# A change to a kernel

A Trainium2 kernel in raw Bass. Each change is traced through the code before it is run; then its result is given, and at the end why.

## The inputs

From the reference program:

~~~python
kernel_name = 'mk_flamingo_gated_d1_seqx_r2_8a8de3'
~~~

The reference program's inputs, by name, type and shape:

~~~text
x: float32 [8, 224, 2048]
ctx_1024: float32 [8, 750, 512]
mask_SxS2_ff0: float32 [224, 750]
g_xattn: float32 [1]
g_ffn: float32 [1]
L0_ffn_Wq: float32 [64, 2048]
L0_ffn_Wr: float32 [48, 64]
L0_ffn_aux_keys: float32 [512, 64]
L0_ffn_aux_values: float32 [512, 2048]
L0_ffn_Wvd: float32 [128, 2048]
L0_ffn_Wvu: float32 [2048, 128]
L0_ffn_Wu1: float32 [512, 2048]
L0_ffn_bu1: float32 [512]
L0_ffn_Wu2: float32 [1, 512]
L0_ffn_bu2: float32 [1]
L0_ffn_gate_w1: float32 []
L0_ffn_gate_bias: float32 []
L0_ffn_log_rel: float32 [512]
~~~

## The kernel

This version passes the check below. Parts that the changes do not touch are left out, as marked.

~~~python
from contextlib import ExitStack
import concourse.bass as bass
from concourse import mybir
ALU = mybir.AluOpType
ACT = mybir.ActivationFunctionType
AX = mybir.AxisListType
F32 = mybir.dt.float32
BF16 = mybir.dt.bfloat16
BATCH, SEQ, HID = 8, 224, 2048
CTX, CDIM = 750, 512
HEADS, KV = 32, 8
REP = HEADS // KV
D = HID // HEADS
GW = REP * D
TOP = 128
REST = SEQ - TOP
QUAD = TOP // REP
NB = REST // QUAD
NCH = 6
CW = 768
LAST = CTX - 5 * 128
MAIN = 512
MID = CTX - MAIN
GROUPS = BATCH * KV
PAIRS = GROUPS // 2
UNITS = REP + NB
NU = GROUPS * UNITS
EPS = 1e-5
BOT, RDIM, NSLOT, TOPK, VB, F1 = 64, 48, 512, 8, 128, HID // 4
KC = HID // 128
# ... lines 31 to 34 left out
STAGE_SLOTS = 3
LATE_STATS = {1: (4, 5), 2: (6, 7), 3: (8, 9), 4: (10, 11), 5: (12, 13)}
EARLY = 3
EARLY_AT = GROUPS - 1 - 4 * EARLY
LOG_STEP = 6
WVU_PIECES = range(4, 8)
FINISH = {8: (0, 1), 9: (2, 3), 10: (4, 5), 11: (6, 7), 12: (8, 9), 13: (10,), 14: (11, 12, 13)}
GATES = (range(0, 7), range(7, 9), range(9, 10), range(10, 11), range(11, 12), range(12, 13))
# ... lines 43 to 57 stand in the diff
        def sb(name, shape, dt=F32):
            return ctx.enter_context(nc.sbuf_tensor(name, shape, dt))
        def pb(name, shape):
            return ctx.enter_context(nc.psum_tensor(name, shape, F32))
        def sem(name):
            return ctx.enter_context(nc.semaphore(name))
# ... lines 64 to 68 left out
        gathered = sb("gathered", [QUAD, NB, REP, 6])
# ... lines 70 to 80 left out
        ln_scale = sb("ln_scale", [128, 1 + NB])
        ln_bias = sb("ln_bias", [128, 1 + NB])
# ... lines 83 to 115 left out
        def carve(phase, shape, dt=F32):
            words = 1
            for n in shape[1:]:
                words *= n
            words = words * (2 if dt == BF16 else 4) // 4
            at = used[phase]
            used[phase] = at + words
            assert used[phase] <= (KEEP if phase == "keep" else KEEP + SHARED), (phase, used[phase])
            ap = arena[0:shape[0], at:at + words]
            ap = ap.bitcast(BF16) if dt == BF16 else ap
            if len(shape) == 3:
                ap = ap.rearrange("p (a b) -> p a b", a=shape[1])
            elif len(shape) == 4:
                ap = ap.rearrange("p (a b c) -> p a b c", a=shape[1], b=shape[2])
            elif len(shape) == 5:
                ap = ap.rearrange("p (a b c d) -> p a b c d", a=shape[1], b=shape[2], c=shape[3])
            return ap
        xa = carve("keep", [128, BATCH, HID])
        w1_raw = carve("keep", [128, KC, F1])
        w1_lo = carve("keep", [128, KC, F1], BF16)
        wq_cat = carve("keep", [128, KC, 2 * BOT], BF16)
        keys_raw = carve("keep", [128, NSLOT])
        rk_aug = carve("keep", [128, NSLOT])
        wq_at = used["keep"]
        wq_raw = carve("keep", [128, KC, BOT])
# ... lines 141 to 143 left out
        mask_sb = carve("attention", [128, 1 + NB, CTX])
        s_sb = carve("attention", [128, RING, CW])
        p_sb = carve("attention", [128, RING, CW])
        p_lo = carve("attention", [128, RING, CW], BF16)
# ... lines 148 to 158 stand in the diff
        h_lo = carve("ffn", [128, 4, 4, 128], BF16)
        stage_at = used["ffn"] + 3 * HID
        x2b = carve("ffn", [128, B_TILES, HID])
        slots = arena[:, stage_at:stage_at + STAGE_SLOTS * (2 * NSLOT + 2 * VB)].rearrange("p (s n) -> p s n", s=STAGE_SLOTS)
        av_stage = slots[:, :, 0:2 * NSLOT].rearrange("p s (k n) -> p s k n", k=2)
        wvd_stage = slots[:, :, 2 * NSLOT:2 * NSLOT + 2 * VB].rearrange("p s (k n) -> p s k n", k=2)
        v2 = carve("ffn", [128, 4, VB])
        b1_rows = carve("ffn", [128, F1])
        w2_rows = carve("ffn", [128, F1])
        w_rows = carve("ffn", [128, NSLOT])
        w_t = carve("ffn", [128, 4, 128])
        z_cat = carve("ffn", [128, TILES, 2, 128], BF16)
        carve("ffn", [128, 264])
        q_aug = carve("ffn", [128, 128])
        q_cat = carve("ffn", [128, 128], BF16)
        rel_rows = carve("ffn", [128, NSLOT])
        q_tmp = carve("ffn", [128, BOT])
        q_rows = carve("ffn", [128, BOT])
        g_rows = carve("ffn", [128, F1])
        wvu = carve("ffn", [128, HID])
        psum = pb("psum", [128, 8, 512])
        flat_ps = psum[:, :, :].rearrange("p b n -> p (b n)")
# ... lines 181 to 190 stand in the diff
            return range(0, 4) if n % 2 == 0 else range(2, NCH)
        def mid_chunks(n):
            return range(4, NCH) if n % 2 == 0 else range(0, 2)
        consts_set = sem("consts_set")
# ... lines 195 to 220 left out
        rest_normed = sem("rest_normed")
        rest_first = sem("rest_first")
        top_second = sem("top_second")
# ... lines 224 to 236 stand in the diff
        turned = sem("turned")
        evac_a = sem("evac_a")
        evac_v = sem("evac_v")
# ... lines 240 to 312 left out
        def place(k):
            window, m = divmod(k, UNITS)
            return window, m
# ... lines 316 to 329 stand in the diff
            else:
                eng.wait_ge(evac_a, evacs_before(n + 1, False))
        def rows_of(t):
            return xa[:, t, :] if t < BATCH else x2b[:, t - BATCH, :]
# ... lines 334 to 341 left out
        TAIL = FINISH[TILES]
        TAIL_SEQ = (7, 0, 1, 3, 4, 5, 2, 7, 0, 1, 3, 4)
        TAIL_BANKS = {(u, n): TAIL_SEQ[4 * i + n] for i, u in enumerate(TAIL) for n in range(4)}
        def tail_user(u, n):
            at = 4 * TAIL.index(u) + n
            users = [k for k in range(at) if TAIL_SEQ[k] == TAIL_SEQ[at]]
# ... lines 348 to 350 left out
        FIRST = -2 * UNITS
        TO_CLOSE = 2
        @block.sync
        def _(sp):
            def load_rest(b):
                sp.dma_start(xb[:, b % 3], x_rest[b]).then_inc(rest_loaded[b % 3], 16)
            def load_top(b):
                sp.dma_start(xa[:, b, :], x_top[b]).then_inc(top_loaded[b], 16)
            def load_k(g):
                for part in range(2):
                    sp.dma_start(k_raw[D * part:D * part + D, g % 2, :], k_t[g]).then_inc(k_loaded[g % 2], 16)
# ... lines 362 to 371 left out
            def spill_rest(b):
                sp.wait_ge(x_added, KV * (b + 1))
                for r in range(REP):
                    for j in range(NB):
                        at = b * REST + j * QUAD
                        sp.dma_start(spill[at:at + QUAD].rearrange("i (g r d) -> i g r d", g=KV, r=REP)[:, :, r, :],
                                     xb[QUAD * r:QUAD * r + QUAD, b % 3, j].rearrange("i (g d) -> i g d", g=KV)).then_inc(spilled[b % 3], 16)
# ... lines 379 to 391 left out
            for dst, src in ((wr_t[:, :], wr), (wr_rows[:, :], wr_rows_in), (scal, scalars), (keys_raw[0:BOT, :], keys_t), (keys_raw[BOT:128, :], keys_t)):
                sp.dma_start(dst[:], src).then_inc(small_loaded, 16)
            sp.wait_ge(pads_set, 1)
            sp.dma_start(rk_aug[BOT:BOT + 1, :], log_rel).then_inc(rel_loaded, 16)
            for window in range(GROUPS):
                b, g = window // KV, window % KV
                if window + 2 < GROUPS:
                    sp.wait_ge(v_split, window + 1)
                    load_v(window + 2)
                    sp.wait_ge(scored, UNITS * (window + 1))
# ... lines 402 to 410 left out
                if g == 2 and b + 2 < BATCH:
                    if b >= 1:
                        sp.wait_ge(spilled[(b + 2) % 3], 16 * REP * NB * ((b - 1) // 3 + 1))
                    load_rest(b + 2)
            def load_piece(i):
                slot = i % STAGE_SLOTS
                sp.dma_start(av_stage[:, slot], av_t[i]).then_inc(v2_loaded[slot], 16)
                sp.dma_start(wvd_stage[:, slot], wvd_t[i]).then_inc(v2_loaded[slot], 16)
            for b in (BATCH - 2, BATCH - 3):
                sp.wait_ge(spilled[b % 3], 16 * REP * NB * (b // 3 + 1))
            sp.dma_start(wvu, wvu_t).then_inc(wvu_loaded, 16)
            sp.wait_ge(scored, NU)
# ... lines 423 to 428 left out
            sp.wait_ge(spilled[(BATCH - 1) % 3], 16 * REP * NB * ((BATCH - 1) // 3 + 1))
# ... lines 430 to 445 left out
        def _(pool):
# ... lines 447 to 459 left out
            for q in range(REP):
                pool.wait_ge(quad_set, q + 1)
                pool.affine_select(out=quad[:, :].rearrange("p (r i) -> p r i", r=REP), in_=quad[:, :].rearrange("p (r i) -> p r i", r=REP),
                                   compare_op=ALU.not_equal, fill=1.0 / REP, base=-QUAD * q, pattern=[[0, REP], [-1, QUAD]],
                                   channel_multiplier=1).then_inc(quad_set, 1)
            def root(i, cols):
# ... lines 466 to 469 left out
                else:
                    pool.wait_ge(rest_spread, 16 * REP * (i - 1))
                    pool.wait_ge(top_merged, i)
                pool.tensor_scalar(ln_ve[:, cols], ln_mv[:, cols, 1], EPS, float(D), ALU.add, ALU.mult).then_inc(ln_ve_done, 1)
            def factors(i, cols):
# ... lines 475 to 480 left out
                if i >= 3:
                    pool.wait_ge(rest_normed, NB * (i - 2))
                pool.tensor_tensor(ln_scale[:, cols], ln_ve[:, cols], ln_half[:, cols], ALU.pow).then_inc(ln_scale_done, 1)
                pool.wait_ge(ln_scale_done, 2 * i + 1)
# ... lines 485 to 496 stand in the diff
                ins.then_inc(small_step, 1)
                pool.wait_ge(small_step, steps[0])
            def root2(first, last):
                cols = slice(first, last)
                pool.wait_ge(mv2_done, last)
                small(pool.tensor_tensor(ga[:, cols], mv_all[:, cols, 1], eps_col[:, cols], ALU.add))
                pool.tensor_tensor(rstd_all[:, cols], ga[:, cols], half_col[:, cols], ALU.pow).then_inc(rstd2_done, last - first)
            whole = slice(0, 1 + NB)
# ... lines 505 to 518 stand in the diff
                if 0 <= n < NU:
# ... lines 520 to 528 stand in the diff
                    pool.tensor_tensor(v_lo[:, g % 2], v_raw[:, g % 2], v_hi[:, g % 2, :, 0:D],
                                       ALU.subtract).then_inc(v_split, 1)
                if m == 2 and window == -1:
                    pool.tensor_scalar(xn_top[:, 1, :], xa[:, 0, 2 * GW:4 * GW], ln_scale[:, 0:1], ln_bias[:, 0:1],
                                       ALU.mult, ALU.add).then_inc(top_second, 1)
                if m == 0 and window >= 0 and window % KV == 3 and window // KV + 1 < BATCH:
                    root(window // KV + 2, whole)
                if m == 1 and window >= 0 and window % KV == 3 and window // KV + 1 < BATCH:
                    factors(window // KV + 2, whole)
                if m == 0 and 4 <= window < 4 + KC:
                    i = window - 4
                    pool.wait_ge(w1_loaded[i // 4], 16)
                    pool.tensor_tensor(w1_lo[:, i, :], w1_raw[:, i, :], high(w1_raw[:, i, :]), ALU.subtract).then_inc(w1_split, 1)
                if window == GROUPS - 2 and m == 4:
                    root2(0, EARLY)
                if m == 0 and 20 <= window < 22:
                    i = window - 20
                    pool.wait_ge(wq_hi_done, 1)
                    pool.tensor_tensor(wq_cat[:, 8 * i:8 * i + 8, BOT:2 * BOT], wq_raw[:, 8 * i:8 * i + 8, :], wq_cat[:, 8 * i:8 * i + 8, 0:BOT],
                                       ALU.subtract).then_inc(wq_split, 1)
            pool.wait_ge(keys_hi_done, 1)
            pool.wait_ge(rk_summed, 1)
            pool.tensor_scalar(keys_raw, keys_raw, float(BOT) ** -0.5, None, ALU.mult).then_inc(keys_split, 1)
            pool.wait_ge(keys_split, 1)
            pool.tensor_tensor(keys_lo[:, :], keys_raw, keys_hi[:, :], ALU.subtract).then_inc(keys_split, 1)
            for t in range(EARLY, TILES):
                root2(t, t + 1)
                if t in WVU_PIECES:
                    n = t - WVU_PIECES[0]
                    cols = slice(512 * n, 512 * n + 512)
# ... lines 559 to 561 left out
                    pool.tensor_tensor(wvu_lo[:, cols], wvu[:, cols], high(wvu[:, cols]), ALU.subtract).then_inc(wvu_split, 1)
            pool.wait_ge(rstd2_done, TILES)
            small(pool.tensor_tensor(ga[:, :], rstd_all[:, :], rstd_all[:, :], ALU.mult))
            pool.tensor_tensor(log_var[:, :], ga[:, :], mv_all[:, :, 1], ALU.mult).then_inc(log_in_done, 1)
# ... lines 566 to 570 left out
            pool.tensor_tensor(base_bias[:, :], gb[:, :], minus_one[:, :], ALU.mult).then_inc(base_ready, 1)
# ... lines 572 to 581 left out
            for tiles in GATES:
                cols = slice(tiles[0], tiles[-1] + 1)
# ... lines 584 to 589 left out
                small(pool.tensor_scalar(ga[:, cols], gb[:, cols], scal_neg[:, 1:2], scal_neg[:, 2:3], ALU.mult, ALU.add))
                sigmoid(cols)
                small(pool.tensor_scalar(gb[:, cols], ga[:, cols], EARLY_EXIT, None, ALU.is_ge))
                small(pool.tensor_tensor(aux_scale[:, cols], ga[:, cols], gb[:, cols], ALU.mult))
                pool.wait_ge(weighed, tiles[-1] + 1)
                small(pool.tensor_tensor(gb[:, cols], wsum_all[:, cols], minus_one[:, cols], ALU.pow))
                small(pool.tensor_tensor(ga[:, cols], gb[:, cols], aux_scale[:, cols], ALU.mult))
                pool.tensor_scalar(aux_scale[:, cols], ga[:, cols], tanh_gf[:, 0:1], None, ALU.mult).then_inc(gate_ready, len(tiles))
# ... lines 598 to 601 left out
            pool.tensor_scalar(last_col[:, 7:8], ga[:, u:u + 1], tanh_gf[:, 0:1], None, ALU.mult).then_inc(factor_ready, 1)
        @block.scalar
        def _(act):
# ... lines 605 to 607 left out
            def norm_top(pair):
                b, at = pair // 4, pair % 4 * 2 * GW
                act.wait_ge(ln_done, b + 2 if b else 1)
                act.activation(xn_top[:, pair % 2, :], xa[:, b, at:at + 2 * GW], ACT.Identity, bias=ln_bias[:, 0:1],
# ... lines 612 to 634 stand in the diff
                if 0 <= n < NU and not evac_on_dve(n):
                    act.wait_ge(turned, n + 1)
                    act.activation(p_sb[:, n % RING, :], flat_ps[:, turned_at(n):turned_at(n) + CW], ACT.Copy).then_inc(evac_a, 1)
                n = k + 4
                if 0 <= n < NU:
                    act.wait_ge(maxed, n + 1)
                    act.activation(s_sb[:, n % RING, 0:CTX], s_sb[:, n % RING, 0:CTX], ACT.Exp, bias=neg_max[:, n % 4, :],
                                   scale=-1.0).then_inc(exped, 1)
                g = window + 1
                if m == 0 and 0 <= g < GROUPS:
                    act.wait_ge(v_loaded[g % 2], 16 * (g // 2 + 1))
                    if g >= 2:
                        act.wait_ge(valued, UNITS * (g - 1))
                    else:
                        act.wait_ge(v_ones_set, 1)
                    act.activation(v_hi[:, g % 2, :, 0:D], v_raw[:, g % 2], ACT.Copy).then_inc(v_hi_done, 1)
                pair = window // 2 + 1
# ... lines 652 to 658 stand in the diff
                        norm_top(4 * (window // KV) + 1 + window % KV)
                    elif later < BATCH and window % KV == 3:
                        norm_top(4 * later)
                    elif later < BATCH and window % KV in (4, 5, 6):
# ... lines 663 to 665 left out
                if window == 2 and m == 2:
                    act.wait_ge(small_loaded, 80)
                    act.activation(tanh_gf[:, :], scal[:, 0:1], ACT.Tanh).then_inc(gf_tanh, 1)
                    act.activation(keys_hi[:, :], keys_raw, ACT.Copy, scale=float(BOT) ** -0.5).then_inc(keys_hi_done, 1)
                if window == 3 and m == 2:
                    act.wait_ge(weights_loaded, 16)
                    act.activation(wq_cat[:, :, 0:BOT], wq_raw, ACT.Copy).then_inc(wq_hi_done, 1)
                if k in (NU - 4, NU - 3):
                    round_h(0, k - (NU - 4))
            def base(u):
                act.wait_ge(base_ready, 1)
                act.activation(rows_of(u), rows_of(u), ACT.Identity, bias=base_bias[:, u:u + 1],
                               scale=base_scale[:, u:u + 1]).then_inc(base_done, 1)
            def query_lo(t):
# ... lines 680 to 682 left out
                act.activation(q_tmp, psum[:, 3, BOT:2 * BOT], ACT.Copy).then_inc(q_half, 1)
# ... lines 684 to 686 left out
            def query_hi(t):
# ... lines 688 to 690 left out
                act.activation(q_cat[0:BOT, :], q_aug[0:BOT, :], ACT.Copy).then_inc(q_cat_hi, 1)
# ... lines 692 to 694 left out
            def weigh(t):
                act.wait_ge(selected, t + 1)
                act.activation(w_rows, w_rows, ACT.Exp, bias=neg_top[:, :], scale=-1.0, accum_out=wsum_all[:, t:t + 1]).then_inc(weighed, 1)
            def copy_w(t):
                act.wait_ge(w_turned, t + 1)
                act.activation(w_t, psum[:, 6, :].rearrange("p (m n) -> p m n", m=4), ACT.Copy).then_inc(w_t_ready, 1)
            def round_z(t):
                act.wait_ge(z_summed, t + 1)
                act.activation(z_cat[:, t, 0, :], psum[:, 6, 0:128], ACT.Copy).then_inc(z_ready, 1)
# ... lines 704 to 706 left out
            act.wait_ge(spilled[(BATCH - 3) % 3], 16 * REP * NB * ((BATCH - 3) // 3 + 1))
            act.activation(g_rows[0:RDIM, :], psum[0:RDIM, 5, :], ACT.Copy, scale=float(RDIM) ** -0.5).then_inc(rk_ready, 1)
            round_h(1, 0)
            act.wait_ge(route_summed, 1)
            act.activation(rk_aug[0:BOT, :], psum[0:BOT, 4, :], ACT.Copy).then_inc(tables_ready, 1)
# ... lines 712 to 715 left out
            for t in range(1, TILES):
                if t + 1 <= TILES:
                    round_h(t, 3)
                if t == 1:
                    act.wait_ge(v2_piece, KC // 2)
                    act.activation(v2, psum[:, 6, :].rearrange("p (m n) -> p m n", m=4), ACT.Copy).then_inc(v2_ready, 1)
# ... lines 722 to 726 left out
                if t == LOG_STEP:
                    act.wait_ge(log_in_done, 1)
                    act.activation(log_var[:, :], log_var[:, :], ACT.Ln, bias=1.0).then_inc(log_var_done, 1)
# ... lines 730 to 737 left out
                if t == 1:
                    act.wait_ge(spilled[(BATCH - 1) % 3], 16 * REP * NB * ((BATCH - 1) // 3 + 1))
# ... lines 740 to 748 left out
            act.activation(last_col[:, 0:1], learned[:, TILES - 1:TILES], ACT.Exp, bias=scal_neg[:, 3:4], scale=-1.0).then_inc(last_exped, 1)
            round_z(TILES - 1)
            act.wait_ge(last_clipped, 1)
            act.activation(last_col[:, 4:5], last_col[:, 3:4], ACT.Exp, bias=scal_neg[:, 2:3], scale=scal_neg[:, 1:2]).then_inc(last_exped, 1)
# ... lines 753 to 757 left out
        def _(pe):
            pe.wait_ge(ident_ready, 1)
            def turn_first(i):
                pe.wait_ge(top_normed, 1)
# ... lines 762 to 768 stand in the diff
                if pair == 1:
                    pe.wait_ge(top_second, 1)
                else:
                    pe.wait_ge(top_normed, pair)
                if pair >= 4:
# ... lines 774 to 780 stand in the diff
            def turn_rows(pair, turns, bank):
                at = pair % 4 * 2 * D
                for i, turn in enumerate(turns):
                    if turn < 2:
                        src = xn_top[:, pair % 2, turn * 128:turn * 128 + 128]
                    elif turn < 2 + NB:
                        src = xn_rest[:, turn - 2, at:at + 2 * D]
                    else:
# ... lines 789 to 826 stand in the diff
                    pe.wait_ge(pads_zero, 1)
                if n >= 2:
                    evac_wait(pe, n - 2)
                for c in main_chunks(n):
                    at = turned_at(n) + c * 128
                    pe.transpose(flat_ps[:, at:at + 128], s_sb[:, n % RING, c * 128:(c + 1) * 128], ident[:, :])
            def turn_mid(n):
                if n >= 1:
                    evac_wait(pe, n - 1)
                for c in mid_chunks(n):
                    at = turned_at(n) + c * 128
                    mm = pe.transpose(flat_ps[:, at:at + 128], s_sb[:, n % RING, c * 128:(c + 1) * 128], ident[:, :])
                mm.then_inc(turned, 1)
            def value(n):
                g, m = n // UNITS, n % UNITS
                u = g % 2
                if m == 0:
# ... lines 844 to 850 stand in the diff
                for c in range(NCH):
                    rows = chunk_rows(c)
                    hi = high(p_sb[0:rows, n % RING, c * 128:(c + 1) * 128])
                    pe.matmul(o, hi, v_hi[0:rows, u, c, :], start=(c == 0), stop=False, skip_group_check=True)
                    pe.matmul(o[:, 0:D], hi, v_lo[0:rows, u, c, :], start=False, stop=False, skip_group_check=True)
                pe.wait_ge(p_split, n + 1)
                for c in range(NCH):
                    rows = chunk_rows(c)
                    lo = p_lo[0:rows, n % RING, c * 128:(c + 1) * 128]
                    mm = pe.matmul(o, lo, v_hi[0:rows, u, c, :], start=False, stop=(c == NCH - 1), skip_group_check=True)
                mm.then_inc(valued, 1)
            def turn_h(t, j):
                pe.wait_ge(h_staged, 4 * t + j + 1)
                if t == 0 and j == 0:
                    pe.wait_ge(maxed, NU)
                if t >= 1 or j >= 2:
                    pe.wait_ge(h_split, 4 * t + j - 1)
                for k in range(4):
                    mm = pe.transpose(psum[:, j % 2, k * 128:(k + 1) * 128], h_rows[:, j % 2, k * 128:(k + 1) * 128], ident[:, :])
                mm.then_inc(h_turned, 1)
            def sum_wide(t, j, halves=range(2)):
# ... lines 872 to 877 left out
                for kk in range(2 * halves[0], 2 * halves[-1] + 2):
                    k = 4 * j + kk
                    for n, (h, w) in enumerate(((h_hi, high(w1_raw[:, k, :])), (h_hi, w1_lo[:, k, :]), (h_lo, high(w1_raw[:, k, :])))):
                        mm = pe.matmul(psum[:, 2, :], h[:, j, kk, :], w, start=(k == 0 and n == 0), stop=(k == KC - 1 and n == 2))
                if 1 in halves:
                    mm.then_inc(w1_quarter, 1)
            def sum_query(t, j):
                pe.wait_ge(h_split, 4 * t + j + 1)
                if t == 0 and j == 0:
                    pe.wait_ge(wq_split, 2)
                    pe.wait_ge(evac_a, evacs_before(NU, False))
                if j == 0 and t >= 1:
                    pe.wait_ge(q_ready, t)
                for kk in range(4):
                    k = 4 * j + kk
                    pe.matmul(psum[:, 3, 0:2 * BOT], h_hi[:, j, kk, :], wq_cat[:, k, :], start=(k == 0), stop=False, skip_group_check=True)
                    mm = pe.matmul(psum[:, 3, 0:BOT], h_lo[:, j, kk, :], wq_cat[:, k, 0:BOT], start=False, stop=(k == KC - 1),
                                   skip_group_check=True)
                mm.then_inc(query_quarter, 1)
            turn_first(0)
            pe.wait_ge(quad_set, 1 + REP)
            pe.wait_ge(own_merged, 1)
# ... lines 900 to 919 stand in the diff
                    turn_q(window)
                if k in (-3, -2):
                    turn_first(k + 4)
            def sum_v2(pieces):
                for i in pieces:
                    pe.wait_ge(v2_loaded[i % STAGE_SLOTS], 32 * (1 + i // STAGE_SLOTS))
                    for kk in range(2):
                        for m in range(4):
                            mm = pe.matmul(psum[:, 6, m * 128:(m + 1) * 128], av_stage[:, i % STAGE_SLOTS, kk, m * 128:(m + 1) * 128],
                                           wvd_stage[:, i % STAGE_SLOTS, kk, :], start=(i == 0 and kk == 0 and m == 0),
                                           stop=(i == KC // 2 - 1 and kk == 1), skip_group_check=True)
                    mm.then_inc(v2_piece, 1)
            def aux_part(t, i):
                part = finish_part(t, i)
                if part is None:
                    return
                u, n = part
# ... lines 937 to 941 left out
                bank = TAIL_BANKS.get((u, n), 7)
# ... lines 943 to 955 left out
                cols = slice(512 * n, 512 * n + 512)
                for first, (z, w) in enumerate(((0, high(wvu[:, cols])), (0, wvu_lo[:, cols]), (1, high(wvu[:, cols])))):
                    mm = pe.matmul(aux_ps(u, n), z_cat[:, u, z, :], w, start=(first == 0), stop=(first == 2))
                mm.then_inc(aux_summed, 1)
            def turn_w(t):
# ... lines 961 to 965 left out
                for m in range(4):
                    mm = pe.transpose(psum[:, 6, m * 128:(m + 1) * 128], w_rows[:, m * 128:(m + 1) * 128], ident[:, :])
                mm.then_inc(w_turned, 1)
            def sum_z(t):
                pe.wait_ge(w_t_ready, t + 1)
                for m in range(4):
                    mm = pe.matmul(psum[:, 6, 0:128], v2[:, m, :], w_t[:, m, :], start=(m == 0), stop=(m == 3))
                mm.then_inc(z_summed, 1)
# ... lines 974 to 999 left out
            pe.wait_ge(x_added, GROUPS)
# ... lines 1001 to 1056 left out
        def _(dve):
            dve.memset(s_sb[:, :, CTX:CW], 0.0).then_inc(pads_zero, 1)
            dve.memset(v_hi[:, :, :, :], 1.0).then_inc(v_ones_set, 1)
            dve.memset(rk_aug[:, :], 0.0).then_inc(pads_set, 1)
            def top_stats(b, c):
                if c == 0:
                    dve.wait_ge(top_loaded[b], 16)
                ins = dve.bn_stats(stats_top[:, c, :], xa[:, b, 512 * c:512 * c + 512])
                if c == 3:
                    ins.then_inc(top_summed, 1)
            def rest_stats(b, j):
                if j == 0:
                    dve.wait_ge(rest_loaded[b % 3], 16 * (b // 3 + 1))
                ins = dve.bn_stats(stats_rest[:, j, :], xb[:, b % 3, j, :])
# ... lines 1071 to 1073 left out
                dve.wait_ge(top_summed, b + 1)
                dve.bn_aggr(ln_mv[:, 0, :], stats_top[:, :, :]).then_inc(top_merged, 1)
            def merge_rest(b):
                dve.wait_ge(rest_gathered, 16 * REP * b)
# ... lines 1078 to 1095 stand in the diff
            for j in range(NB):
                rest_stats(0, j)
            dve.wait_ge(rest_summed, 1)
# ... lines 1099 to 1105 stand in the diff
            dve.tensor_tensor(own_sq[:, :], own_dev[:, :], own_dev[:, :], ALU.mult).then_inc(own_step, 1)
            dve.wait_ge(own_step, 2)
            dve.tensor_tensor(own_sum[:, :], own_sq[:, :], own_mv[:, :, 1], ALU.add).then_inc(own_step, 1)
            dve.tensor_copy(ln_mv[:, 1:1 + NB, 0], psum[:, 5, 0:NB])
# ... lines 1110 to 1113 left out
            def add_part(g, units):
                b, slot = g // KV, g % KV
                o = mix_ps[:, g % 2, 0:UNITS * (D + 1)].rearrange("p (m e) -> p m e", m=UNITS)
                if units[0] == 0:
                    dve.wait_ge(valued, UNITS * (g + 1))
                    inverse = mix_ps[:, g % 2, 512 - UNITS:512]
                    dve.reciprocal(inverse, o[:, :, D]).then_inc(den_done, 1)
                    dve.wait_ge(den_done, 2 * g + 1)
                    dve.tensor_scalar(r_den[:, :], inverse, tanh_gx[:, 0:1], None, ALU.mult).then_inc(den_done, 1)
# ... lines 1123 to 1129 stand in the diff
                if units[-1] == UNITS - 1:
                    ins.then_inc(x_added, 1)
            def stats_of(t):
                if t >= BATCH:
# ... lines 1134 to 1146 left out
            def stage_h(t, j):
                rows = rows_of(t)
# ... lines 1149 to 1152 left out
                dve.tensor_scalar(h_rows[:, j % 2, :], rows[:, 512 * j:512 * j + 512], mv_all[:, t, 0:1], rstd_all[:, t:t + 1],
                                  ALU.subtract, ALU.mult).then_inc(h_staged, 1)
            def next_stats(window, m):
# ... lines 1156 to 1160 left out
                b, at = divmod(window + 5, KV)
                b += 1
                if m == 2 and window >= 3 and b < BATCH and at < NB:
                    rest_stats(b, at)
                elif m == 2 and window >= 3 and b < BATCH and at < NB + 4:
                    top_stats(b, at - NB)
            def split_h(t, j):
                dve.wait_ge(h_hi_done, 4 * t + j + 1)
                dve.tensor_tensor(h_lo[:, j], psum[:, j % 2, :].rearrange("p (k n) -> p k n", k=4), h_hi[:, j],
                                  ALU.subtract).then_inc(h_split, 1)
            for k in range(FIRST, NU + TO_CLOSE):
                window, m = place(k)
                n = k + 4
# ... lines 1174 to 1180 stand in the diff
                n = k + 2
                if 0 <= n < NU and evac_on_dve(n):
                    dve.wait_ge(turned, n + 1)
                    dve.tensor_copy(p_sb[:, n % RING, :], flat_ps[:, turned_at(n):turned_at(n) + CW]).then_inc(evac_v, 1)
                if m == 0 and window >= 1:
                    add_part(window - 1, range(0, 3))
                if m == 1 and window >= 1:
                    add_part(window - 1, range(3, UNITS))
                pair = window // 2 + 1
# ... lines 1190 to 1203 stand in the diff
                    if window % KV == 2 and m == 2:
                        merge_top(b)
                        merge_rest(b)
                if m == 2 and EARLY_AT <= window < EARLY_AT + 4 * EARLY:
                    u, c = divmod(window - EARLY_AT, 4)
# ... lines 1209 to 1215 left out
                if k == NU - 5:
                    stage_h(0, 0)
                    stage_h(0, 1)
                if k in (NU - 3, NU - 2):
                    split_h(0, k - (NU - 3))
                    stage_h(0, k - (NU - 3) + 2)
            dve.wait_ge(x_added, GROUPS)
            for b in range(BATCH - 3, BATCH - 1):
                dve.wait_ge(spilled[b % 3], 16 * REP * NB * (b // 3 + 1))
# ... lines 1225 to 1227 left out
            def dot(t):
                dve.wait_ge(gelu_done, t + 1)
                dve.tensor_tensor_reduce(g_rows, g_rows, w2_rows, 1.0, 0.0, ALU.mult, ALU.add, learned[:, t:t + 1]).then_inc(dotted, 1)
            def select(t, between=None):
# ... lines 1232 to 1245 left out
                dve.scalar_tensor_tensor(w_rows, w_rows, -1.0e30, rel_rows, ALU.mult, ALU.add).then_inc(logits_done, 1)
                dve.wait_ge(logits_done, t + 1)
                dve.tensor_tensor_reduce(w_rows, psum[:, 5, :], w_rows, -1.0, 3.4e38, ALU.add, ALU.min, neg_top[:, :]).then_inc(selected, 1)
            def preact(t):
# ... lines 1250 to 1254 left out
                dve.tensor_tensor(g_rows, psum[:, 2, :], b1_rows, ALU.add).then_inc(preact_done, 1)
            def join_query(t):
# ... lines 1257 to 1259 left out
                dve.tensor_tensor(q_rows, psum[:, 3, 0:BOT], q_tmp, ALU.add).then_inc(q_joined, 1)
# ... lines 1261 to 1265 left out
            def split_query(t):
                dve.wait_ge(q_cat_hi, t + 1)
                dve.tensor_tensor(q_cat[BOT:128, :], q_aug[0:BOT, :], q_cat[0:BOT, :], ALU.subtract).then_inc(q_cat_done, 1)
            def finish(t, i):
                part = finish_part(t, i)
# ... lines 1271 to 1278 left out
                rows = rows_of(u)[:, 512 * n:512 * n + 512]
                dve.scalar_tensor_tensor(rows, aux_ps(u, n), aux_scale[:, u:u + 1], rows, ALU.mult, ALU.add).then_inc(y_added, 1)
            def split_z(t):
                dve.wait_ge(z_ready, t + 1)
                dve.tensor_tensor(z_cat[:, t, 1, :], psum[:, 6, 0:128], z_cat[:, t, 0, :], ALU.subtract).then_inc(z_split, 1)
# ... lines 1284 to 1308 left out
            for t in range(1, TILES):
# ... lines 1310 to 1332 left out
                if t == LOG_STEP:
                    dve.wait_ge(log_var_done, 1)
                    dve.tensor_reduce(log_sum[:, :], log_var[:, :], AX.X, ALU.add).then_inc(log_summed, 1)
# ... lines 1336 to 1348 left out
                if t == LOG_STEP:
                    dve.wait_ge(mean_summed, 1)
                    dve.tensor_scalar(log_mean[:, :], psum[:, 7, 0:1], 1.0 / ROWS, 1e-6, ALU.mult, ALU.add).then_inc(mean_scaled, 1)
# ... lines 1352 to 1354 left out
            done = [0]
            def last(ins):
                done[0] += 1
                ins.then_inc(last_step, 1)
                dve.wait_ge(last_step, done[0])
# ... lines 1360 to 1384 left out
def kernel(**inputs):
# ... lines 1386 to 1391 left out
    c, xs, mk = a["ctx_1024"], a["x"], a["mask_SxS2_ff0"]
# ... lines 1393 to 1431 left out
~~~

## The check

Each version is built for the chip and then run in the instruction-level simulator with its race detector on. The run must end, and the outputs must be finite and agree with the reference within bounds. A version can fail by a data race, a semaphore race, a deadlock, NaN or inf, wrong values, a read of memory that it has not written, or a refusal by the build. The simulator fills memory that was never written with NaN and refuses most reads of bytes that still belong to an earlier tile.

## Change 1, to the kernel above

~~~diff
--- before.py
+++ after.py
@@ -43,15 +43,16 @@
 ONE_EXP_CAP = 80.0
 EULER = 2.718281828459045
 RING = 3
+DVE_EVACS = (1, 7)
 def high(ap):
     return ap.bitcast(BF16)[..., 1::2]
 def chunk_rows(c):
     return LAST if c == NCH - 1 else 128
 def evac_on_dve(n):
-    return False
+    return n % (2 * UNITS) in DVE_EVACS
 def evacs_before(n, on_dve):
-    whole, part = divmod(n, UNITS)
-    return sum(whole + (1 if m < part else 0) for m in range(UNITS) if evac_on_dve(m) == on_dve)
+    whole, part = divmod(n, 2 * UNITS)
+    return sum(whole + (1 if m < part else 0) for m in range(2 * UNITS) if evac_on_dve(m) == on_dve)
 def flamingo_block(nc, x_top, x_rest, k_t, v_rows, mask, g_x, av_t, wvd_t, w1_t, wq_t, wr, wr_rows_in, keys_t, log_rel, rel, b1, w2, wvu_t,
                    scalars, spill, out):
     with ExitStack() as ctx:
@@ -148,11 +149,11 @@
         xn_top = carve("attention", [128, 2, 2 * GW])
         xn_rest = carve("attention", [128, NB, KV * D])
         k_raw = carve("attention", [128, 2, CTX])
-        k_lo = carve("attention", [128, 2, CTX], BF16)
+        carve("attention", [128, CTX])
         v_raw = carve("attention", [128, 2, NCH, D])
         v_hi = carve("attention", [128, 2, NCH, D + 1], BF16)
         v_lo = carve("attention", [128, 2, NCH, D], BF16)
-        q_t = carve("attention", [128, 2, 2, UNITS, 128], BF16)
+        q_t = carve("attention", [128, 2, UNITS, 128])
         xb = carve("attention", [128, 3, NB, KV * D])
         h_rows = carve("ffn", [128, 2, 512])
         h_hi = carve("ffn", [128, 4, 4, 128], BF16)
@@ -181,10 +182,7 @@
         mix_ps = psum[:, 6:8, :]
         def score_at(n):
             return 0 if n % 2 == 0 else 2 * 512 - MID
-        def score_cols(n, main):
-            if n % 2 == 0:
-                return slice(0, MAIN) if main else slice(MAIN, CTX)
-            return slice(MID, CTX) if main else slice(0, MID)
+        SCORE_STEPS = ((slice(512, 750), slice(238, 476)), (slice(0, 274), slice(476, 750)), (slice(274, 512), slice(0, 238)))
         def turned_at(n):
             return 3 * 512 + n % 2 * CW
         def main_chunks(n):
@@ -224,13 +222,12 @@
         spilled = [sem(f"spilled{i}") for i in range(3)]
         k_loaded = [sem("k_loaded0"), sem("k_loaded1")]
         v_loaded = [sem("v_loaded0"), sem("v_loaded1")]
-        k_split = sem("k_split")
         v_hi_done = sem("v_hi_done")
         v_split = sem("v_split")
         q_turned = sem("q_turned")
-        q_hi_done = sem("q_hi_done")
-        q_hi_own = sem("q_hi_own")
-        q_split = sem("q_split")
+        q_first = sem("q_first")
+        q_copied = sem("q_copied")
+        middle_written = sem("middle_written")
         scored = sem("scored")
         maxed = sem("maxed")
         exped = sem("exped")
@@ -316,14 +313,14 @@
         def turned_slot(n):
             u, m = n // UNITS % 2, n % UNITS
             if m < REP:
-                return m % 2, (0 if u == 0 else 5) + m // 2
-            return u, 2 + (m - REP)
+                return (0 if u == 0 else 5) + m // 2
+            return 2 + (m - REP)
+        def crossed(cols):
+            return cols.rearrange("p (q a d) -> p q a d", a=2, d=D)
         def turn_range(window):
             return range(0, 4) if window % 2 == 0 else range(4, 7)
         FIRST_TURNS = (range(0, 2), range(2, 5), range(5, 7))
         FIRST_BANK = (1, 0, 1)
-        def queries_before(pair):
-            return 4 * pair + 2 if pair else 0
         def evac_wait(eng, n):
             if evac_on_dve(n):
                 eng.wait_ge(evac_v, evacs_before(n + 1, True))
@@ -485,12 +482,6 @@
                 pool.tensor_tensor(ln_neg[:, cols], ln_mv[:, cols, 0], ln_scale[:, cols], ALU.mult).then_inc(ln_scale_done, 1)
                 pool.wait_ge(ln_scale_done, 2 * i + 2)
                 pool.tensor_tensor(ln_bias[:, cols], ln_neg[:, cols], ln_minus[:, cols], ALU.mult).then_inc(ln_done, 1)
-            def split_k(g):
-                pool.wait_ge(k_loaded[g % 2], 32 * (g // 2 + 1))
-                if g >= 2:
-                    pool.wait_ge(scored, UNITS * (g - 1))
-                pool.tensor_tensor(k_lo[:, g % 2, :], k_raw[:, g % 2, :], high(k_raw[:, g % 2, :]),
-                                   ALU.subtract).then_inc(k_split, 1)
             steps = [0]
             def small(ins):
                 steps[0] += 1
@@ -505,14 +496,18 @@
             top_col, rest_cols = slice(0, 1), slice(1, 1 + NB)
             root(0, top_col)
             factors(0, top_col)
-            split_k(0)
             root(1, rest_cols)
             factors(1, rest_cols)
             pool.wait_ge(ln_done, 2)
             for cols, done in ((slice(0, 2 * D), rest_first), (slice(2 * D, KV * D), rest_widened)):
                 for j in range(NB):
-                    pool.tensor_scalar(xn_rest[:, j, cols], xb[:, 0, j, cols], ln_scale[:, 1 + j:2 + j], ln_bias[:, 1 + j:2 + j],
-                                       ALU.mult, ALU.add).then_inc(done, 1)
+                    scale, bias = ln_scale[:, 1 + j:2 + j], ln_bias[:, 1 + j:2 + j]
+                    if j == 1:
+                        dst, src = crossed(xn_rest[:, j, cols]), crossed(xb[:, 0, j, cols])
+                        pool.tensor_scalar(dst[:, :, 1, :], src[:, :, 0, :], scale, bias, ALU.mult, ALU.add)
+                        pool.tensor_scalar(dst[:, :, 0, :], src[:, :, 1, :], scale, bias, ALU.mult, ALU.add).then_inc(done, 1)
+                    else:
+                        pool.tensor_scalar(xn_rest[:, j, cols], xb[:, 0, j, cols], scale, bias, ALU.mult, ALU.add).then_inc(done, 1)
             for k in range(FIRST, NU):
                 window, m = place(k)
                 n = k + 2
@@ -520,9 +515,6 @@
                     evac_wait(pool, n)
                     pool.tensor_tensor(p_lo[:, n % RING, :], p_sb[:, n % RING, :], high(p_sb[:, n % RING, :]),
                                        ALU.subtract).then_inc(p_split, 1)
-                g = window + 2
-                if m == 5 and 1 <= g < GROUPS:
-                    split_k(g)
                 g = window + 1
                 if m == 2 and 0 <= g < GROUPS:
                     pool.wait_ge(v_hi_done, g + 1)
@@ -612,23 +604,25 @@
                                scale=ln_scale[:, 0:1]).then_inc(top_normed, 1)
             def norm_rest(b, j):
                 act.wait_ge(ln_done, b + 2)
-                act.activation(xn_rest[:, j, :], xb[:, b % 3, j, :], ACT.Identity, bias=ln_bias[:, 1 + j:2 + j],
-                               scale=ln_scale[:, 1 + j:2 + j]).then_inc(rest_normed, 1)
+                scale, bias = ln_scale[:, 1 + j:2 + j], ln_bias[:, 1 + j:2 + j]
+                if j == 1:
+                    dst, src = crossed(xn_rest[:, j, :]), crossed(xb[:, b % 3, j, :])
+                    act.activation(dst[:, :, 1, :], src[:, :, 0, :], ACT.Identity, bias=bias, scale=scale)
+                    act.activation(dst[:, :, 0, :], src[:, :, 1, :], ACT.Identity, bias=bias, scale=scale).then_inc(rest_normed, 1)
+                else:
+                    act.activation(xn_rest[:, j, :], xb[:, b % 3, j, :], ACT.Identity, bias=bias, scale=scale).then_inc(rest_normed, 1)
             def round_h(t, j):
                 act.wait_ge(h_turned, 4 * t + j + 1)
                 if t >= 1:
                     act.wait_ge(w1_quarter, 4 * (t - 1) + j + 1)
                 act.activation(h_hi[:, j], psum[:, j % 2, :].rearrange("p (k n) -> p k n", k=4), ACT.Copy).then_inc(h_hi_done, 1)
-            def round_q(bank, pair, half, turns, count):
-                act.wait_ge(q_turned, count)
-                act.activation(q_t[D * half:D * half + D, pair % 2, half, turns[0]:turns[-1] + 1, :],
-                               mix_ps[D * half:D * half + D, bank, 0:128 * len(turns)].rearrange("p (t n) -> p t n", n=128),
-                               ACT.Copy).then_inc(q_hi_done, 1)
-            def round_first(i):
-                for half in range(2):
-                    round_q(FIRST_BANK[i], 0, half, FIRST_TURNS[i], i + 1)
+            def copy_first(i):
+                turns = FIRST_TURNS[i]
+                act.wait_ge(q_turned, i + 1)
+                act.activation(q_t[:, 0, turns[0]:turns[-1] + 1, :],
+                               mix_ps[:, FIRST_BANK[i], 0:128 * len(turns)].rearrange("p (t n) -> p t n", n=128), ACT.Copy).then_inc(q_first, 1)
             norm_top(0)
-            round_first(0)
+            copy_first(0)
             for k in range(FIRST, NU):
                 window, m = place(k)
                 n = k + 2
@@ -652,7 +646,7 @@
                 if m == 4 and 1 <= pair < PAIRS:
                     act.wait_ge(q_turned, window + 4)
                 if k in (-3, -2):
-                    round_first(k + 4)
+                    copy_first(k + 4)
                 later = (window - 3) // KV + 1
                 if m == 6 and window >= 1:
                     if window % KV in (1, 2):
@@ -762,7 +756,7 @@
                 if i == 1:
                     pe.wait_ge(rest_first, NB)
                 if i == 2:
-                    pe.wait_ge(q_split, 2)
+                    pe.wait_ge(q_first, 1)
                 turn_rows(0, FIRST_TURNS[i], FIRST_BANK[i])
             def turn_q(window):
                 pair = window // 2 + 1
@@ -774,7 +768,7 @@
                     pe.wait_ge(rest_normed, NB * (pair // 4 - 1) + (2 if pair % 4 == 0 and window % 2 == 0 else NB))
                 if window == 0:
                     pe.wait_ge(rest_widened, NB)
-                    pe.wait_ge(q_split, 6)
+                    pe.wait_ge(q_first, 3)
                 if window >= 1:
                     pe.wait_ge(x_added, window)
                 turn_rows(pair, turn_range(window), (window + 1) % 2)
@@ -789,38 +783,30 @@
                         src = xn_top[:, pair % 2, GW + (turn - 5) * 128:GW + (turn - 5) * 128 + 128]
                     mm = pe.transpose(mix_ps[:, bank, i * 128:(i + 1) * 128], src, ident[:, :])
                 mm.then_inc(q_turned, 1)
-            def score_main(n):
-                g, m = n // UNITS, n % UNITS
-                pair = g // 2
-                half, turn = turned_slot(n)
-                if m == 0:
-                    pe.wait_ge(k_split, g + 1)
-                if g % 2 == 0 and m in (0, 1):
-                    pe.wait_ge(q_split, queries_before(pair) + m + 1)
-                if pair == 0 and (g, m) == (0, REP):
-                    pe.wait_ge(q_split, 3)
-                if pair == 0 and g == 1 and m in (0, 1):
-                    pe.wait_ge(q_split, 5 + m)
-                if pair > 0 and (g % 2, m) in ((0, UNITS - 1), (1, 1)):
-                    pe.wait_ge(q_split, queries_before(pair) + 3 + half)
-                if n >= 2:
-                    pe.wait_ge(maxed, n - 1)
-                for i in range(2):
-                    cols = score_cols(n, True)
-                    kk = high(k_raw[:, g % 2, cols]) if i == 0 else k_lo[:, g % 2, cols]
-                    pe.matmul(flat_ps[:, score_at(n) + cols.start:score_at(n) + cols.stop], q_t[:, pair % 2, half, turn, :], kk,
-                              start=(i == 0), stop=(i == 1))
-            def score_mid(n):
-                g = n // UNITS
-                half, turn = turned_slot(n)
-                if n >= 1:
-                    pe.wait_ge(maxed, n)
-                for i in range(2):
-                    cols = score_cols(n, False)
-                    kk = high(k_raw[:, g % 2, cols]) if i == 0 else k_lo[:, g % 2, cols]
-                    mm = pe.matmul(flat_ps[:, score_at(n) + cols.start:score_at(n) + cols.stop], q_t[:, g // 2 % 2, half, turn, :], kk,
-                                   start=(i == 0), stop=(i == 1))
-                mm.then_inc(scored, 1)
+            def score_pair(a):
+                pair, at = divmod(a, 2 * UNITS)
+                for n in (a, a + 1):
+                    g = n // UNITS
+                    if n % UNITS == 0:
+                        pe.wait_ge(k_loaded[g % 2], 32 * (g // 2 + 1))
+                if pair == 0 and at in (0, REP, REP + 2):
+                    pe.wait_ge(q_first, {0: 1, REP: 2, REP + 2: 3}[at])
+                if pair >= 1 and at in (0, REP + 2):
+                    pe.wait_ge(q_copied, 2 * pair - 1 if at == 0 else 2 * pair)
+                if a >= 2:
+                    pe.wait_ge(maxed, a)
+                for i, step in enumerate(SCORE_STEPS):
+                    for half in range(2):
+                        n = a + half
+                        rows, cols = slice(D * half, D * half + D), step[half]
+                        if i == 2 and half == 1:
+                            pe.wait_ge(middle_written, a // 2 + 1)
+                        mm = pe.matmul(flat_ps[:, score_at(n) + cols.start:score_at(n) + cols.stop], q_t[rows, pair % 2, turned_slot(n), :],
+                                       k_raw[rows, n // UNITS % 2, cols], start=True, stop=True)
+                        if i == 0 and half == 0:
+                            mm.then_inc(middle_written, 1)
+                        if i == 2:
+                            mm.then_inc(scored, 1)
             def turn_main(n):
                 pe.wait_ge(exped, n + 1)
                 if n == 0:
@@ -844,7 +830,10 @@
                     pe.wait_ge(v_split, g + 1)
                     if g >= 2:
                         pe.wait_ge(x_added, g - 1)
-                    pe.wait_ge(q_split, min(2 * g + 6, 4 * PAIRS + 2) if g else 4)
+                    if g == 0:
+                        pe.wait_ge(q_first, 2)
+                    else:
+                        pe.wait_ge(q_copied, min(g, GROUPS - 2))
                 evac_wait(pe, n)
                 at = m * (D + 1)
                 o = mix_ps[:, g % 2, at:at + D + 1]
@@ -900,20 +889,18 @@
             pe.matmul(psum[:, 5, 0:NB], quad[:, :], own_mv[:, :, 0], start=True, stop=True).then_inc(own_averaged, 1)
             for k in range(FIRST, NU):
                 window, m = place(k)
+                if k % 2 == 0 and 0 <= k + 4 < NU:
+                    score_pair(k + 4)
                 if 0 <= k + 2 < NU:
                     turn_main(k + 2)
                     turn_mid(k + 2)
-                if 0 <= k + 5 < NU:
-                    score_main(k + 5)
                 if k >= 0:
                     value(k)
                 if k in (NU - 4, NU - 3):
                     turn_h(0, k - (NU - 4))
                 if k == NU - 2:
                     sum_wide(0, 0)
-                if 0 <= k + 5 < NU:
-                    score_mid(k + 5)
-                if k + 5 == 0:
+                if k + 4 == 0:
                     pe.wait_ge(own_step, 3)
                     pe.matmul(psum[:, 3, 0:NB], quad[:, :], own_sum[:, :], start=True, stop=True).then_inc(own_spread, 1)
                 if m == 2 and 1 <= window // 2 + 1 < PAIRS:
@@ -1078,18 +1065,6 @@
                 for j in range(NB):
                     ins = dve.bn_aggr(mv_rest[:, j, :], gathered[:, j, :, :])
                 ins.then_inc(rest_merged, 1)
-            def split_q(bank, pair, half, turns, count):
-                if pair == 0:
-                    dve.wait_ge(q_hi_done, count)
-                else:
-                    dve.wait_ge(q_hi_own, count - 6)
-                dve.tensor_tensor(q_t[D - D * half:2 * D - D * half, pair % 2, half, turns[0]:turns[-1] + 1, :],
-                                  mix_ps[D * half:D * half + D, bank, 0:128 * len(turns)].rearrange("p (t n) -> p t n", n=128),
-                                  q_t[D * half:D * half + D, pair % 2, half, turns[0]:turns[-1] + 1, :],
-                                  ALU.subtract).then_inc(q_split, 1)
-            def split_first(i):
-                for half in range(2):
-                    split_q(FIRST_BANK[i], 0, half, FIRST_TURNS[i], 2 * i + half + 1)
             for c in range(4):
                 top_stats(0, c)
             merge_top(0)
@@ -1099,7 +1074,6 @@
             for j in range(NB):
                 ins = dve.bn_aggr(own_mv[:, j, :], stats_rest[:, j, :])
             ins.then_inc(own_merged, 1)
-            split_first(0)
             dve.wait_ge(own_averaged, 1)
             dve.tensor_tensor(own_dev[:, :], own_mv[:, :, 0], psum[:, 5, 0:NB], ALU.subtract).then_inc(own_step, 1)
             dve.wait_ge(own_step, 1)
@@ -1123,7 +1097,8 @@
                     dve.wait_ge(den_done, 2 * g + 2)
                 for m in units:
                     if m < REP:
-                        xs = xa[:, b, slot * GW + m * D:slot * GW + m * D + D]
+                        at = slot * GW + (m ^ g % 2) * D
+                        xs = xa[:, b, at:at + D]
                     else:
                         xs = xb[:, b % 3, m - REP, slot * D:slot * D + D]
                     ins = dve.scalar_tensor_tensor(xs, o[:, m, 0:D], r_den[:, m:m + 1], xs, ALU.mult, ALU.add)
@@ -1174,7 +1149,9 @@
                 if n == REP:
                     dve.wait_ge(mask_rest_loaded, 16)
                 if 0 <= n < NU:
-                    dve.wait_ge(scored, n + 1)
+                    dve.wait_ge(scored, n // 2 * 2 + 2)
+                    if n % 2 == 1 and n >= RING:
+                        dve.wait_ge(turned, n - RING + 1)
                     dve.tensor_tensor_reduce(s_sb[:, n % RING, 0:CTX], flat_ps[:, score_at(n):score_at(n) + CTX],
                                              mask_sb[:, max(n % UNITS - REP + 1, 0), :],
                                              -1.0, 3.4e38, ALU.add, ALU.min, neg_max[:, n % 4, :]).then_inc(maxed, 1)
@@ -1190,14 +1167,8 @@
                 if m == 3 and 1 <= pair < PAIRS:
                     turns = turn_range(window)
                     dve.wait_ge(q_turned, window + 4)
-                    for half in range(2):
-                        dve.tensor_copy(q_t[D * half:D * half + D, pair % 2, half, turns[0]:turns[-1] + 1, :],
-                                        mix_ps[D * half:D * half + D, (window + 1) % 2, 0:128 * len(turns)].rearrange("p (t n) -> p t n", n=128)
-                                        ).then_inc(q_hi_own, 1)
-                if m in (4, 5) and 1 <= pair < PAIRS:
-                    split_q((window + 1) % 2, pair, m - 4, turn_range(window), 2 * (window + 3) + m - 4 + 1)
-                if k in (-2, -1):
-                    split_first(k + 3)
+                    dve.tensor_copy(q_t[:, pair % 2, turns[0]:turns[-1] + 1, :],
+                                    mix_ps[:, (window + 1) % 2, 0:128 * len(turns)].rearrange("p (t n) -> p t n", n=128)).then_inc(q_copied, 1)
                 next_stats(window, m)
                 b = window // KV + 1
                 if 0 <= window < GROUPS and b < BATCH:
~~~

### Trace

1. The hunks, in order:
   - `DVE_EVACS = (1, 7)` makes `evac_on_dve` period 14, with `evacs_before` to match.
   - `k_lo` becomes an unnamed carve. `q_t` becomes fp32 [128, 2, 7, 128].
   - `SCORE_STEPS` replaces `score_cols`.
   - `k_split`, `q_hi_done`, `q_hi_own` and `q_split` go. `q_first`, `q_copied` and `middle_written` come.
   - `turned_slot` returns only a slot, and `crossed` is new.
   - Pool loses `split_k` and swaps the halves of `xn_rest` for j = 1.
   - ACT `norm_rest` does the same swap. `copy_first` replaces `round_first`.
   - PE: `score_pair` replaces `score_main` and `score_mid`, and the waits of `turn_first`, `turn_q` and `value` are renamed.
   - DVE: `split_q` goes, `add_part` indexes head `m ^ g % 2`, the max waits change, and one `tensor_copy` fills `q_t`.

2. Space. `k_lo` took 2·750 bf16 = 750 words, and the pad takes 750 fp32 words. `q_t` was 2·2·7·128 bf16 = 1792 words, and is now 2·7·128 = 1792. Later offsets do not move.

3. Does each unit pair the right query with its half? Units a (even) and a+1 use partitions 0:64 and 64:128.
   - Group 0: m = 0..3 have half m % 2 and slots 0,0,1,1, so heads 0..3.
   - Group 1: n = 7+m, so m = 0 has half 1 of slot 5, which is head 1. The unit computes head m^1, and `at = slot * GW + (m ^ g % 2) * D` adds it there (`%` binds before `^`).
   - Rest units of group 0 are m = 4,5,6 with halves 0,1,0; of group 1, halves 1,0,1. The even group sits in half 0 except where swapped. Only j = 1 (m = 5) is swapped, by `dst[:, :, 1, :]` from `src[:, :, 0, :]` and the converse. All match.
   - `k_raw` holds `k_t[g]` in both halves through `for part in range(2)`, so q·k is complete over K = 64.

4. PSUM columns. Even units start at 0: 512..750 (bank 1), 0..274 and 274..512 (bank 0). Odd units start at 786: columns 238..476 land at 1024..1262 and 476..750 at 1262..1536 (bank 2), 0..238 at 786..1024 (bank 1). Each covers 750 columns and no write crosses a bank.

5. Two row tiles may run together, and the Trainium skill's PSUM page says different row tiles must not write one bank at once. Bank pairs per step are (1, 2), (0, 2), (0, 1). Could step 2 of the odd unit meet step 0 of the even unit in bank 1? `pe.wait_ge(middle_written, a // 2 + 1)` stands before it, and the even unit's first matmul raises that once per pair. The next pair waits `maxed >= a`, which needs both former units finished. Neither overlap can happen.

6. Each matmul has `start=True`, so the odd middle clears the bits of bank 1 before the even unit is read. The Trainium skill's PSUM page says only bits are cleared and the data stays readable. Nothing accumulates across these writes, so the values survive.

7. Operands: lhsT and rhs both start at partition 0 or 64, both fp32, N ≤ 274. The `own_averaged` matmul is already fp32. Legal.

8. First trips. PE at k = -4 runs `score_pair(0)`: `k_loaded[0] >= 32` and `q_first >= 1`. The latter comes from `copy_first(0)` ahead of ACT's loop, after `turn_first(0)`. No `maxed` wait applies for a = 0, so PE reaches `own_spread`. At k = -3 and -2 `turn_first(1)` and `(2)` follow; the second reuses bank 7 after `q_first >= 1`. Units 4, 5 (k = 0) wait for 2, giving slots 2..4; units 6, 7 (k = 2) wait for 3. At k = -2 `score_pair(2)` waits maxed 2, which DVE gives at its k = -4 and -3. No cycle.

9. Removed waits on `s_sb`. Slot n % 3 is rewritten by DVE for unit n while PE must have turned n-3. Even n = a: `score_pair(a)` is issued at k = a-4, after turn(a-3) at k = a-5, and matmuls complete in program order on the TensorE page, so scored suffices. Odd n = a+1 needs turn(a-2), issued after the pair; is that open? `dve.wait_ge(turned, n - RING + 1)` asks for a-1, exactly unit a-2. It also implies exp n-4 is over for `neg_max`. For n = 1 the slot is fresh.

10. Could that wait deadlock? At k odd, DVE waits turned k+2, which is PE iteration k-1. That iteration needs maxed for units up to k+2 at most (DVE iteration k-2), exped k+1 and evac k. The DVE evac at k = -1 (unit 1) waits turned 2, from PE iteration -1, whose `turn_mid(1)` needs evac 0 by ACT at its k = -2. Acyclic. At the end, DVE k = 443 takes unit 447 and waits turned 445, from PE k = 442; `turn_h` at k = 444 then gets maxed 448.

11. DVE evacs. Unit 1: `evac_wait` asks `evac_v >= evacs_before(2, True)` = 1. Unit 7 asks 2, unit 15 asks 3. Bank 4 is shared by consecutive units, but `turn_mid(n)` waits evac n-1, so ACT and DVE never read it together. Overwriting `p_sb[n % 3]`: turned n+1 follows value(n-3), which itself waited `p_split`. `sum_query` now waits only ACT's evacs, yet the last DVE evac (441) was awaited by PE in turn(443).

12. Query buffers. The copy of window w raises `q_copied` to w+1. At at = 0 the wait 2·pair-1 covers slots 0..3 (window 2·pair-2); at 6, 2·pair covers slots 4..6. PE meets them at windows 2·pair-1 (m = 3) and 2·pair (m = 2), later than the copies. Last pair 31 asks 61 and 62; copies total 62 (windows 0..61). Overwriting `q_t[pair % 2]` waits `q_turned`, raised by PE behind the scores of pair-2. `value` for g waits `min(g, 62)`, so the transposes' bank is drained first; g = 0 needs `q_first` 2 for bank 6.

13. K reload. `scored >= 7` is met by step 2 of unit 6, raised before unit 7's; all group 0 reads of `k_raw[0]` precede it. Unit 7 reads `k_raw[1]`. The load lines themselves are left out. `scored >= NU` now arrives before turn(444) instead of after; printed offsets put the staging slots over `xn_top`, `xn_rest` and `k_raw`, and b1/w2 over `q_t`, all finished by then. Which loads follow at once is left out.

14. Two-op norms. The j = 1 first half carries no increment. ACT is strict FIFO, and each Pool core runs its share in order, so the second's completion covers the first. `rest_first`, `rest_widened` and `rest_normed` still count 3 per batch.

15. Weighing: no fault was found. The riskiest new access is the odd unit's write into bank 1 from the other row tile, closed by the `middle_written` wait; next is the `s_sb` rewrite, closed by the `turned` wait. Remaining doubt lies in left-out lines. The forecast is a pass.

Verdict before the run: it passes the check (chance of passing: 86 in 100).

### Result

The version passed the check. It also gave the right result on a Trainium2 chip.

## Why change 1 passed

A near version failed with a data race:

~~~text
PsumBankConflict: PSUM bank conflict (core 0): DVE READ(psum) and the earlier PE WRITE(psum) both use PSUM bank 1, partitions 0-31, and nothing orders them: the earlier instruction is PE instruction #19 and engine DVE is only synchronized with PE instructions through #18.
Prior Instruction I-4639 :  PE Matmult wait:S[middle_written]>=2 out=[dt.float32@psum_set+786:[[4096, 128], [1, 238]]] in=[dt.float32@arena_set+3570232:[[55112, 64], [1, 238]], dt.float32@arena_set+3574152:[[55112, 64], [1, 128]]] start_tensor_calc=True stop_tensor_calc=True tile_size=(64, 128) tile_position=(64, 0)  update:S[scored]++1
[cut]
~~~

From that version to this one:

~~~diff
--- before.py
+++ after.py
@@ -1150,5 +1150,5 @@
                     dve.wait_ge(mask_rest_loaded, 16)
                 if 0 <= n < NU:
-                    dve.wait_ge(scored, n + 1)
+                    dve.wait_ge(scored, n // 2 * 2 + 2)
                     if n % 2 == 1 and n >= RING:
                         dve.wait_ge(turned, n - RING + 1)
~~~

The easiest place to break is PSUM bank 1 inside one score pair. The even unit's scores fill flat columns 0 to 749 and the odd unit's 786 to 1535, so bank 1 (512 to 1023) holds the tail of one and the head of the other. The odd unit's columns 786 to 1023 are written last in the pair, by a matmul issued after the even unit's final one, which raises `scored`.

`dve.wait_ge(scored, n // 2 * 2 + 2)` keeps this right: for even n it asks n + 2, so both units are complete before `tensor_tensor_reduce` reads. For odd n it equals n + 1.

The near version asked `n + 1` for even n as well. The message's write goes to `psum_set+786`, 238 columns, at `tile_position=(64, 0)`, with `middle_written` at 2: that is unit 3. The read is likely unit 2's maximum, which needed only `scored` 3; DVE was synchronized through PE #18, and the write is #19.

The deciding rule, in the message and on the Trainium skill's PSUM page, is that two engines must be ordered per bank and partition quadrant even when their columns differ.

The trace in hindsight. The forecast was right. The deciding point was only half closed. Step 6 says the odd middle comes "before the even unit is read", but quotes no line for it; the changed `scored` wait supplies that order. Step 5 tests bank 1 only between two PE writes, and step 15 ranks that and the `s_sb` rewrite as riskiest, passing over the DVE read against the odd unit's write. Recounts agree: 786 to 1023 lie in bank 1, 448 units, 62 copies, last DVE evacuation at unit 441. Step 13 rested partly on left-out load lines, and step 15 left the left-out lines as the remaining doubt; the pass on simulator and chip settles that these did not fail in those runs.

To carry over. When two units' scores share a PSUM bank and are written as a pair, check that the reader of the first unit waits for the last write into that bank by either unit, not just for its own unit's completion count.
